# A change to a kernel

A Trainium2 kernel in raw Bass. Each change is traced through the code before it is run; then its result is given, and at the end why.

## The inputs

From the reference program:

~~~python
kernel_name = 'mk_vit_tower_d1_tok_img768_r4_7be031'
~~~

The reference program's inputs, by name, type and shape:

~~~text
x: float32 [8, 3, 128, 128]
L0_tok_W: float32 [192, 768]
L0_tok_b: float32 [192]
L0_attn_wq: float32 [192, 192]
L0_attn_bq: float32 [192]
L0_attn_wk: float32 [192, 192]
L0_attn_bk: float32 [192]
L0_attn_wv: float32 [192, 192]
L0_attn_bv: float32 [192]
L0_attn_wo: float32 [192, 192]
L0_attn_bo: float32 [192]
L0_ffn_phi: float32 [192, 32, 32]
L0_ffn_scale: float32 [1]
L0_ffn_w1: float32 [32, 192, 768]
L0_ffn_b1: float32 [32, 768]
L0_ffn_w2: float32 [32, 768, 192]
L0_ffn_b2: float32 [32, 192]
~~~

## The kernel

This version passes the check below. Parts that the changes do not touch are left out, as marked.

~~~python
import concourse.bass as bass
from concourse import mybir
from contextlib import ExitStack
F32 = mybir.dt.float32
F32R = mybir.dt.float32r
ALU = mybir.AluOpType
ACT = mybir.ActivationFunctionType
AX = mybir.AxisListType
P = 128
B, L, D = 8, 64, 192
DC = D - P
NT = B * L // P
PK = 6
E, S, H = 32, 32, 768
HT = H // P
ROWS = S * B
EG = 4
NG = E // EG
GC = EG * S
# ... lines 20 to 25 stand in the diff
    ctx = ExitStack()
    with ctx:
        def sb(name, shape, dt=F32):
            return ctx.enter_context(nc.sbuf_tensor(name, shape, dt))
        def sem(name):
            return ctx.enter_context(nc.semaphore(name))
        rawA = sb("rawA", [P, EG, H + HT * D + HT])
        rawC = sb("rawC", [DC, EG, H])
        w1h = sb("w1h", [P, 2, H], F32R)
        w1l = sb("w1l", [P, 2, H], F32R)
        w1c = sb("w1c", [P, 2, H], F32R)
        w2s = sb("w2s", [P, 2, HT, 2 * D], F32R)
        xABh = sb("xABh", [P, EG, ROWS], F32R)
# ... lines 39 to 46 left out
        eog = sb("eog", [P, B, D])
        cws = sb("cws", [P, NT, GC])
        cwT = sb("cwT", [P, NT * P])
        dwn = sb("dwn", [P, NT, GC])
        pe_exp = sb("pe_exp", [P, NT, E * S])
        gate = sb("gate", [P, NT, E])
        gexp = sb("gexp", [P, NT, E])
        gateT = sb("gateT", [E, NT * P])
        xnp = sb("xnp", [P, B, D + DC])
        ident = sb("ident", [P, P])
        ones = sb("ones", [P, P])
        mhalf = sb("mhalf", [P, E * S // P])
        h = sb("h", [P, NT, D])
# ... lines 60 to 66 stand in the diff
        bqk_c = sb("bqk_c", [DC, 2])
        phA = sb("phA", [P, E * S])
        phC = sb("phC", [DC, E * S])
        scl = sb("scl", [P, 1])
        b2s = sb("b2s", [E, D])
        st = sb("st", [P, NT, 6])
        mv = sb("mv", [P, NT, 2])
        ve = sb("ve", [P, NT])
        rstd = sb("rstd", [P, NT])
        rve = sb("rve", [P, NT])
        pw = sb("pw", [P, NT, 2])
        pwr = sb("pwr", [P, NT, 2])
        f2n = sb("f2n", [P, NT])
        pss = sb("pss", [P, E * S // P])
        pinv = sb("pinv", [P, E * S // P])
# ... lines 82 to 84 left out
        mE = sb("mE", [P, NT, E])
        nM = sb("nM", [P, NT])
        tE = sb("tE", [P, NT, E])
        sE = sb("sE", [P, NT, E])
        rE = sb("rE", [P, NT, E])
        uE = sb("uE", [P, NT, E])
        uS = sb("uS", [P, NT])
        ru = sb("ru", [P, NT])
        xTs = pe_exp[:, 0:3, :].rearrange("p a n -> p (a n)").rearrange("p (k t) -> p k t", k=PK)
        phsq = pe_exp[:, 3, :]
        wtk = eog[:, 0:PK, :]
        qA, kA = hf[:, 0:512], hf[:, 512:1024]
        qC, kC = hf[0:DC, 1024:1536], hf[0:DC, 1536:2048]
        yA, yC = hf[:, 2048:2560], hf[0:DC, 2560:3072]
        phsqC = hf[0:DC, 2048:3072]
        dsc = phsq.rearrange("p (c n) -> p c n", n=P)
        phAh, phAl = (hh[:, a, 0:4, :].rearrange("p t r -> p (t r)") for a in range(2))
        phCs = hl[:, 0, 0:4, :].rearrange("p t r -> p (t r)")
        uABh, uABl, uCh, uCl = (x[:, 0:2, :].rearrange("p a r -> p (a r)") for x in (xABh, xABl, xCh, xCl))
        prob = cws
        probT = cwT
        R = ctx.enter_context(nc.psum_tensor("R", [P, 4, 512], F32))
        EO = ctx.enter_context(nc.psum_tensor("EO", [P, 2, 512], F32))
        Y = ctx.enter_context(nc.psum_tensor("Y", [P, 2, 512], F32))
        G = 3
        tok_in, bias_in, attn_in, phi_in, b2_in = (sem(n) for n in ("tok_in", "bias_in", "attn_in", "phi_in", "b2_in"))
        w1_in = [sem(f"w1_in{s}") for s in range(EG)]
        w2_in = [sem(f"w2_in{s}") for s in range(EG)]
        eo_in = [sem(f"eo_in{s}") for s in range(EG)]
        out_done = sem("out_done")
        const_up, id_up = sem("const_up"), sem("id_up")
        tok_mm, ve_up, rstd_up, xn1_up = (sem(n) for n in ("tok_mm", "ve_up", "rstd_up", "xn1_up"))
# ... lines 117 to 123 stand in the diff
        lg_mm, lgm_up, lge_up, nM_up, tE_up, rE_up, gate_up, gT_mm, gT_up = (
            sem(n) for n in ("lg_mm", "lgm_up", "lge_up", "nM_up", "tE_up", "rE_up", "gate_up", "gT_mm", "gT_up"))
        link_s = sem("dve_link")
        w1_hi, w1_lo, w2_hi, w2_lo = (sem(n) for n in ("w1_hi", "w1_lo", "w2_hi", "w2_lo"))
        f1_bank, gelu_bank, h_hi, h_hi1, h_lo = (sem(n) for n in ("f1_bank", "gelu_bank", "h_hi", "h_hi1", "h_lo"))
        f2_bank, eo_cp, eo_add = (sem(n) for n in ("f2_bank", "eo_cp", "eo_add"))
        cws_up, cwT_mm, cwT_up, comb = (sem(n) for n in ("cws_up", "cwT_mm", "cwT_up", "comb"))
        dwn_up = sem("dwn_up")
        sl_mm, sl_hi, sl_lo = (sem(n) for n in ("sl_mm", "sl_hi", "sl_lo"))
        block = ctx.enter_context(nc.Block())
        def wait(eng, s, value):
            if not isinstance(value, int) or value > 0:
                eng.wait_ge(s, value)
        def groups(eng, body):
            body(0, True, False)
            with eng.Fori(1, NG - 1) as j:
                body(j, False, False)
            body(NG - 1, False, True)
        def load(slot, e):
            nc.sync.dma_start(rawA[:, slot, 0:H], wA[bass.ds(e, 1), :, 0:H]).then_inc(w1_in[slot], 16)
            nc.sync.dma_start(rawC[:, slot, :], wC[bass.ds(e, 1), :, :]).then_inc(w1_in[slot], 16)
            nc.sync.dma_start(rawA[:, slot, H:], wA[bass.ds(e, 1), :, H:]).then_inc(w2_in[slot], 16)
        def hidden(par, k):
            at = (par * HT + 2 * k) * ROWS
            return hf[:, at:at + 2 * ROWS].rearrange("p (t r) -> p t r", t=2)
        def slot_bank(q):
            return R[:, (G, 0, 1, 2)[q], :].rearrange("p (b n) -> p n b", b=4)
# ... lines 151 to 162 stand in the diff
            sp.dma_start(phC[:, :], phi[P:D, :]).then_inc(phi_in, 16)
# ... lines 164 to 170 stand in the diff
            sp.dma_start(bqk[:, :], bqkAB).then_inc(attn_in, 16)
            sp.dma_start(bqk_c[:, :], bqkC).then_inc(attn_in, 16)
            for e in range(EG):
                load(e, e)
            sp.dma_start(b2s[:, :], b2).then_inc(b2_in, 16)
            def body(j, first, last):
                for i in range(EG):
                    e = j * EG + i
                    for r in range(2):
                        sp.wait_ge(eo_add, e * 2 + (r + 1))
                        if i == 0 and r == 0:
                            wait(sp, comb, j)
                        at = S * i + SB * r
                        sp.dma_start(eog[at:at + SB, :, :], eot[:, r, :]).then_inc(eo_in[i], 16)
                    if not last:
                        sp.wait_ge(w1_lo, e + 1)
                        sp.wait_ge(w2_lo, e + 1)
                        sp.wait_ge(gelu_bank, e * 3 + 3)
                        load(i, e + EG)
            groups(sp, body)
            for t in range(2):
                sp.wait_ge(fin_up, t + 1)
                sp.dma_start(out_v[:, 2 * t:2 * t + 2, :], xn[:, 2 * t:2 * t + 2, :]).then_inc(out_done, 16)
            sp.wait_ge(out_done, 32)
        @block.gpsimd
        def _(pool):
            nc.gpsimd.memset(ident[:, :], 0.0).then_inc(id_up, 1)
            nc.gpsimd.memset(ones[:, :], 1.0).then_inc(const_up, 1)
            nc.gpsimd.memset(mhalf[:, :], -0.5).then_inc(const_up, 1)
            pool.wait_ge(id_up, 1)
            nc.gpsimd.affine_select(out=ident[:, :], in_=ident[:, :], compare_op=ALU.not_equal, fill=1.0, base=0,
                                    pattern=[[-1, P]], channel_multiplier=1).then_inc(id_up, 1)
            nc.gpsimd.memset(prob[:, :, :], 0.0).then_inc(const_up, 1)
            nc.gpsimd.memset(xnp[:, :, :], 0.0).then_inc(const_up, 1)
            pool.wait_ge(const_up, 4)
            pool.wait_ge(phss_up, 1)
            nc.gpsimd.tensor_tensor(pinv[:, :], pss[:, :], mhalf[:, :], ALU.pow).then_inc(pinv_up, 1)
# ... lines 208 to 228 stand in the diff
                return nc.gpsimd.tensor_tensor(
# ... lines 230 to 238 stand in the diff
                    if i == 0:
                        wait(pool, cwT_mm, j)
                        for t in range(NT):
                            x = weights(cws, j, t, gexp)
                        x.then_inc(cws_up, 1)
                    if i == 1 and not last:
                        pool.wait_ge(sl_mm, j * 4 + 4)
                        for t in range(NT):
                            weights(dwn, j + 1, t, rE).then_inc(dwn_up, 1)
            groups(pool, body)
        @block.scalar
        def _(act):
            act.wait_ge(phi_in, 32)
            nc.scalar.activation(phsq, phA[:, :], ACT.Square)
            nc.scalar.activation(phsqC, phC[:, :], ACT.Square).then_inc(phsq_up, 1)
            def w1_split(e, par, slot, grp):
                act.wait_ge(w1_in[slot], grp * 32 + 32)
                wait(act, f1_bank, (e - 2) * 3 + 3 if not isinstance(e, int) or e >= 2 else 0)
                nc.scalar.activation(w1h[:, par, :], rawA[:, slot, 0:H], ACT.Copy).then_inc(w1_hi, 1)
                nc.scalar.activation(w1c[0:DC, par, :], rawC[:, slot, :], ACT.Copy).then_inc(w1_hi, 1)
            def w2_split(e, par, slot, grp):
                act.wait_ge(w2_in[slot], grp * 16 + 16)
                wait(act, f2_bank, (e - 2) * 2 + 2 if not isinstance(e, int) or e >= 2 else 0)
                nc.scalar.activation(w2s[:, par, :, 0:D],
                                     rawA[:, slot, H:H + HT * D].rearrange("p (t d) -> p t d", t=HT),
                                     ACT.Copy).then_inc(w2_hi, 1)
            def gelu(n, par, slot, grp):
                act.wait_ge(w2_in[slot], grp * 16 + 16)
                wait(act, h_lo, (n - 2) * 3 + 3 if not isinstance(n, int) or n >= 2 else 0)
                for k in range(3):
                    act.wait_ge(f1_bank, n * 3 + (k + 1))
                    for m in range(2):
                        t = 2 * k + m
                        at = par * HT * ROWS + t * ROWS
                        g = nc.scalar.activation(hf[:, at:at + ROWS], R[:, k, m * ROWS:(m + 1) * ROWS], ACT.Gelu,
                                                 bias=rawA[:, slot, H + HT * D + t:H + HT * D + t + 1])
                    g.then_inc(gelu_bank, 1)
                act.wait_ge(gelu_bank, n * 3 + 2)
                wait(act, f2_bank, (n - 2) * 2 + 2 if not isinstance(n, int) or n >= 2 else 0)
                nc.scalar.activation(hh[:, par, 2:4, :], hidden(par, 1), ACT.Copy).then_inc(h_hi1, 1)
            def slots_hi(jj):
                for q in range(4):
# ... lines 281 to 290 stand in the diff
                    act.wait_ge(attn_in, 64)
                    act.wait_ge(phss_mm, 1)
                act.wait_ge(qk_mm, t + 1)
                nc.scalar.activation(qA[:, c], R[:, t, 0:P], ACT.Identity, bias=bqk[:, 0:1])
                nc.scalar.activation(qC[:, c], R[0:DC, t, P:2 * P], ACT.Identity, bias=bqk_c[:, 0:1])
                nc.scalar.activation(kA[:, c], R[:, t, 2 * P:3 * P], ACT.Identity, bias=bqk[:, 1:2])
                nc.scalar.activation(kC[:, c], R[0:DC, t, 3 * P:4 * P], ACT.Identity,
                                     bias=bqk_c[:, 1:2]).then_inc(qk_up, 1)
            def exps(t):
                act.wait_ge(nmx_up, t + 1)
                act.wait_ge(const_up, 4)
                for a in range(2):
                    r = slice(L * a, L * a + L)
                    x = nc.scalar.activation(prob[r, t, L * a:L * a + L], R[r, t, L * a:L * a + L], ACT.Exp,
                                             bias=nmx[r, t:t + 1], accum_out=asum[r, t:t + 1])
                x.then_inc(exp_up, 1)
            def pT(t):
                act.wait_ge(pT_mm, t + 1)
                nc.scalar.activation(probT[:, P * t:P * t + P], R[:, t, P:2 * P], ACT.Copy).then_inc(pT_up, 1)
            def yT(t):
                c = slice(P * t, P * t + P)
                act.wait_ge(y_mm, t + 1)
                nc.scalar.activation(yA[:, c], R[:, t, 2 * P:3 * P], ACT.Copy)
# ... lines 314 to 322 stand in the diff
            def logits(t):
                act.wait_ge(lgm_up, t + 1)
# ... lines 325 to 335 stand in the diff
            nc.scalar.activation(gateT[:, :], EO[0:E, 0, :], ACT.Copy).then_inc(gT_up, 1)
            gelu(0, 0, 0, 0)
            def body(j, first, last):
                for i in range(EG):
                    e = j * EG + i
                    more = not (last and i == EG - 1)
                    if not (last and i >= EG - 2):
                        w1_split(e + 2, i % 2, (i + 2) % EG, j + (i + 2) // EG)
                    if more:
                        gelu(e + 1, (i + 1) % 2, (i + 1) % EG, j + (i + 1) // EG)
                    if more:
                        w2_split(e + 1, (i + 1) % 2, (i + 1) % EG, j + (i + 1) // EG)
                    for r in range(2):
                        act.wait_ge(f2_bank, e * 2 + (r + 1))
                        wait(act, eo_add, e * 2 + (r - 1))
                        nc.scalar.activation(eol[:, r, :], EO[:, r, D:2 * D], ACT.Copy).then_inc(eo_cp, 1)
                        if r == 0:
                            if i == 1:
                                act.wait_ge(cwT_mm, j + 1)
                                wait(act, comb, j)
                                nc.scalar.activation(cwT[:, :], R[:, G, :], ACT.Copy).then_inc(cwT_up, 1)
# ... lines 357 to 360 left out
        def _(dve):
            links = [0]
            def link(ins):
                links[0] += 1
                ins.then_inc(link_s, 1)
                dve.wait_ge(link_s, links[0])
            def w1_split(e, par, slot, grp):
                dve.wait_ge(w1_hi, e * 2 + 1)
                nc.vector.tensor_tensor(w1l[:, par, :], rawA[:, slot, 0:H], w1h[:, par, :].bitcast(F32), ALU.subtract)
                dve.wait_ge(w1_hi, e * 2 + 2)
                nc.vector.tensor_tensor(w1c[DC:P, par, :], rawC[:, slot, :], w1c[0:DC, par, :].bitcast(F32),
                                        ALU.subtract).then_inc(w1_lo, 1)
            def w2_split(e, par, slot, grp):
                dve.wait_ge(w2_hi, e + 1)
                nc.vector.tensor_tensor(w2s[:, par, :, D:2 * D],
                                        rawA[:, slot, H:H + HT * D].rearrange("p (t d) -> p t d", t=HT),
                                        w2s[:, par, :, 0:D].bitcast(F32), ALU.subtract).then_inc(w2_lo, 1)
            def h_split(n, par):
                wait(dve, f2_bank, (n - 2) * 2 + 2 if not isinstance(n, int) or n >= 2 else 0)
# ... lines 380 to 382 left out
                def lo(k):
                    nc.vector.tensor_tensor(hl[:, par, 2 * k:2 * k + 2, :], hidden(par, k),
                                            hh[:, par, 2 * k:2 * k + 2, :].bitcast(F32), ALU.subtract).then_inc(h_lo, 1)
                hi(0)
                dve.wait_ge(h_hi, n * 2 + 1)
                lo(0)
                hi(2)
                dve.wait_ge(h_hi1, n + 1)
                lo(1)
                dve.wait_ge(h_hi, n * 2 + 2)
                lo(2)
            def slots_lo(jj):
                for q in range(4):
                    hi, lo = ((xABh, xABl), (xCh, xCl))[q % 2]
# ... lines 397 to 405 stand in the diff
            def norm1(t):
# ... lines 407 to 418 stand in the diff
                    r = slice(L * a, L * a + L)
                    x = nc.vector.tensor_reduce(nmx[r, t:t + 1], R[r, t, L * a:L * a + L], AX.X, ALU.max, negate=True)
                x.then_inc(nmx_up, 1)
            def probs(t):
                dve.wait_ge(exp_up, t + 1)
                link(nc.vector.reciprocal(arec[:, t:t + 1], asum[:, t:t + 1]))
                nc.vector.tensor_scalar(prob[:, t, :], prob[:, t, :], arec[:, t:t + 1], None,
# ... lines 426 to 433 stand in the diff
                link(nc.vector.reciprocal(rve[:, t:t + 1], pw[:, t, 0:1]))
                nc.vector.tensor_scalar(pw[:, t, 1:2], mv[:, t, 1:2], rve[:, t:t + 1], L2_EPS2 / D, ALU.mult,
                                        ALU.max).then_inc(pw_up, 1)
            def norm2(t):
                dve.wait_ge(pwr_up, t + 1)
                link(nc.vector.tensor_scalar(f2n[:, t:t + 1], pwr[:, t, 0:1], pwr[:, t, 1:2], float(D) ** -0.5,
                                             ALU.mult, ALU.mult))
                nc.vector.tensor_scalar(xn[:, t, :], h[:, t, :], mv[:, t, 0:1], f2n[:, t:t + 1], ALU.subtract,
                                        ALU.mult).then_inc(xn2_up, 1)
            def bc(x):
# ... lines 444 to 449 stand in the diff
                                        ALU.subtract).then_inc(lgm_up, 1)
                nc.vector.tensor_reduce(nM[:, t:t + 1], mE[:, t, :], AX.X, ALU.max, negate=True).then_inc(nM_up, 1)
            def sums(t):
                dve.wait_ge(lge_up, t + 1)
# ... lines 454 to 471 stand in the diff
                                        ALU.subtract).then_inc(phl_up, 1)
# ... lines 473 to 499 stand in the diff
            link(nc.vector.tensor_reduce(uS[:, :], uE[:, :, :], AX.X, ALU.add))
            link(nc.vector.reciprocal(ru[:, :], uS[:, :]))
# ... lines 502 to 507 stand in the diff
                for i in range(EG):
                    e = j * EG + i
                    more = not (last and i == EG - 1)
                    if not (last and i >= EG - 2):
                        w1_split(e + 2, i % 2, (i + 2) % EG, j + (i + 2) // EG)
                    if more:
                        h_split(e + 1, (i + 1) % 2)
                    if more and i != 2:
                        w2_split(e + 1, (i + 1) % 2, (i + 1) % EG, j + (i + 1) // EG)
                    for r in range(2):
                        dve.wait_ge(eo_cp, e * 2 + (r + 1))
                        if not (first and i == 0):
                            dve.wait_ge(eo_in[(i - 1) % EG], (j + 1 if i else j) * EO_IN)
                        nc.vector.tensor_tensor(eot[:, r, :], EO[:, r, 0:D], eol[:, r, :], ALU.add).then_inc(eo_add, 1)
                        if r == 0 and i == 2:
                            if not last:
                                slots_lo(j + 1)
                            w2_split(e + 1, (i + 1) % 2, (i + 1) % EG, j + (i + 1) // EG)
            groups(dve, body)
            dve.wait_ge(comb, NG)
            for t in range(2):
                nc.vector.tensor_tensor(xn[:, 2 * t:2 * t + 2, :],
                                        Y[:, t, 0:2 * D].rearrange("p (a d) -> p a d", a=2),
                                        h[:, 2 * t:2 * t + 2, :], ALU.add).then_inc(fin_up, 1)
        @block.tensor
        def _(pe):
            mm = nc.tensor.matmul
            pe.wait_ge(phsq_up, 1)
            pe.wait_ge(const_up, 4)
            for c in range(E * S // P):
# ... lines 538 to 561 stand in the diff
                pe.wait_ge(attn_in, 64)
                for w in range(2):
                    at = 2 * P * w
                    mm(R[:, t, at:at + P], wat[:, w, 0:P], xT2[:, 0, c], start=True, stop=False)
                    mm(R[:, t, at:at + P], watC[:, w, 0:P], xT2[0:DC, 1, c], start=False, stop=True)
                    mm(R[0:DC, t, at + P:at + 2 * P], wat[:, w, P:D], xT2[:, 0, c], start=True, stop=False)
                    x = mm(R[0:DC, t, at + P:at + 2 * P], watC[:, w, P:D], xT2[0:DC, 1, c], start=False, stop=True)
# ... lines 569 to 576 stand in the diff
                mm(R[:, t, 0:P], qA[:, c], kA[:, c], start=True, stop=False)
                mm(R[:, t, 0:P], qC[:, c], kC[:, c], start=False, stop=True).then_inc(sc_mm, 1)
            def pT(t):
                pe.wait_ge(prob_up, t + 1)
                nc.tensor.transpose(R[:, t, P:2 * P], prob[:, t, :], ident[:, :]).then_inc(pT_mm, 1)
            def yT(t):
                c = slice(P * t, P * t + P)
                pe.wait_ge(pT_up, t + 1)
                pe.wait_ge(v_up, t + 1)
                mm(R[:, t, 2 * P:3 * P], v[:, t, 0:P], probT[:, c], start=True, stop=True)
                mm(R[0:DC, t, 3 * P:4 * P], v[:, t, P:D], probT[:, c], start=True, stop=True).then_inc(y_mm, 1)
# ... lines 588 to 600 stand in the diff
                pe.wait_ge(xnT_up, t + 1)
                wait(pe, lgm_up, t - 1)
                for a in range(2):
                    bank = logit_banks(t)[:, a, :]
                    n = slice(512 * a, 512 * a + 512)
                    mm(bank, uABh[:, c], phAh[:, n], start=True, stop=False)
                    mm(bank, uABh[:, c], phAl[:, n], start=False, stop=False)
                    mm(bank, uABl[:, c], phAh[:, n], start=False, stop=False)
                    mm(bank, uCh[:, c], phCs[:, n], start=False, stop=False)
# ... lines 610 to 619 stand in the diff
                    part = (slice(0, P), slice(P, 2 * P))[q % 2]
                    if q == 0:
                        wait(pe, cwT_up, jj)
                    else:
                        wait(pe, gelu_bank, jj * 12 + (q - 3))
                    for b in range(4):
                        bi = 4 * (q // 2) + b
                        x = mm(R[:, (G, 0, 1, 2)[q], GC * b:GC * b + GC], xnp[:, bi, part],
                               dwn[:, bi // 2, :], start=True, stop=True)
                    x.then_inc(sl_mm, 1)
            def f1(n, par, slot):
                pe.wait_ge(w1_lo, n + 1)
                for k in range(3):
                    wait(pe, gelu_bank, (n - 1) * 3 + (k + 1) if not isinstance(n, int) or n >= 1 else 0)
                    for m in range(2):
                        t = 2 * k + m
                        c = slice(P * t, P * t + P)
                        o = R[:, k, m * ROWS:(m + 1) * ROWS]
                        mm(o, w1h[:, par, c], xABh[:, slot, :], start=True, stop=False)
                        mm(o, w1h[:, par, c], xABl[:, slot, :], start=False, stop=False)
                        mm(o, w1l[:, par, c], xABh[:, slot, :], start=False, stop=False)
                        mm(o, w1c[:, par, c], xCh[:, slot, :], start=False, stop=False)
                        x = mm(o, w1c[:, par, c], xCl[:, slot, :], start=False, stop=True)
                    x.then_inc(f1_bank, 1)
            def f2(e, par, r):
# ... lines 645 to 647 left out
                wait(pe, eo_add, e * 2 + (r - 1))
                for t in range(HT):
                    rows = slice(P * r, P * r + P)
                    mm(EO[:, r, 0:2 * D], hh[:, par, t, rows], w2s[:, par, t, :], start=(t == 0), stop=False)
                    x = mm(EO[:, r, 0:D], hl[:, par, t, rows], w2s[:, par, t, 0:D], start=False, stop=(t == HT - 1))
                x.then_inc(f2_bank, 1)
            def combine(j, last):
# ... lines 655 to 657 left out
                for b in range(B):
                    half, at = L * (b % 2), D * ((b // 2) % 2)
                    x = mm(Y[half:half + L, b // 4, at:at + D], cwT[:, L * b:L * b + L], eog[:, b, :],
                           start=False, stop=last, skip_group_check=True)
                x.then_inc(comb, 1)
            pe.wait_ge(xnp_up, B)
            pe.wait_ge(lgm_up, NT)
            slots(0)
            pe.wait_ge(gate_up, 1)
            for t in range(NT):
                nc.tensor.transpose(EO[0:E, 0, P * t:P * t + P], gate[:, t, :], ident[:, :]).then_inc(gT_mm, 1)
# ... lines 669 to 672 left out
            for t in range(NT):
                mm(Y[:, t // 2, D * (t % 2):D * (t % 2) + D], gateT[:, P * t:P * t + P], b2s[:, :],
                   start=(t % 2 == 0), stop=False, skip_group_check=True)
            def body(j, first, last):
                for i in range(EG):
# ... lines 678 to 685 left out
                    if i == 1:
                        pe.wait_ge(cws_up, j + 1)
                        pe.wait_ge(sl_lo, j * 4 + 4)
                        for t in range(NT):
                            x = nc.tensor.transpose(R[:, G, P * t:P * t + P], cws[:, t, :], ident[:, :])
# ... lines 691 to 696 left out
_INS = ["xT", "wtokT", "rowbias", "wattnAB", "wattnC", "bqkAB", "bqkC", "phi", "scale", "b2", "wA", "wC"]
def kernel(**inputs):
    import numpy as np
    import concourse.bacc as bacc
    from concourse.bass_utils import run_bass_kernel_spmd
    def t(name):
        return np.asarray(inputs[name])
    x = t("x").reshape(B, 3, L, 2, P).transpose(4, 1, 3, 0, 2).reshape(P, PK, B * L)
    wtok = t("L0_tok_W").T.reshape(PK, P, D).transpose(1, 0, 2)
    attn = np.stack([t(f"L0_attn_w{c}").T for c in "qkvo"], axis=1)
    bqk = np.stack([t("L0_attn_bq"), t("L0_attn_bk")], axis=1)
    w1, b1, w2 = t("L0_ffn_w1"), t("L0_ffn_b1"), t("L0_ffn_w2")
    w2p = w2.reshape(E, HT, P, D).transpose(0, 2, 1, 3).reshape(E, P, HT * D)
    b1p = b1.reshape(E, HT, P).transpose(0, 2, 1)
# ... lines 711 to 717 stand in the diff
        "bqkC": bqk[P:],
        "phi": t("L0_ffn_phi").reshape(D, E * S),
        "scale": t("L0_ffn_scale"),
        "b2": t("L0_ffn_b2"),
        "wA": np.concatenate([w1[:, :P, :], w2p, b1p], axis=2),
        "wC": w1[:, P:, :],
    }
    arrays = {k: np.ascontiguousarray(a) for k, a in arrays.items()}
    nc = bacc.Bacc("TRN2", target_bir_lowering=False, num_devices=1)
    args = [nc.dram_tensor(f"{k}_dram", arrays[k].shape, mybir.dt.from_np(arrays[k].dtype), kind="ExternalInput").ap()
            for k in _INS]
    args.append(nc.dram_tensor("out_dram", (B, L, D), F32, kind="ExternalOutput").ap())
    vit_block(nc, *args)
    r = run_bass_kernel_spmd(nc, [{f"{k}_dram": arrays[k] for k in _INS}], core_ids=[0])
    return r.results[0]["out_dram"]
~~~

## The check

Each version is built for the chip and then run in the instruction-level simulator with its race detector on. The run must end, and the outputs must be finite and agree with the reference within bounds. A version can fail by a data race, a semaphore race, a deadlock, NaN or inf, wrong values, a read of memory that it has not written, or a refusal by the build. The simulator fills memory that was never written with NaN and refuses most reads of bytes that still belong to an earlier tile.

## Change 1, to the kernel above

~~~diff
--- before.py
+++ after.py
@@ -20,6 +20,7 @@
 EO_IN = 2 * 16
 LN_EPS = 1e-5
 L2_EPS2 = 1e-24
+TILE_US = 8.0
 SB = S // 2
 def vit_block(nc, xT, wtokT, rowbias, wattnAB, wattnC, bqkAB, bqkC, phi, scale, b2, wA, wC, out):
     out_v = out.rearrange("b l d -> (b l) d").rearrange("(t p) d -> p t d", p=P)
@@ -60,7 +61,7 @@
         xn = sb("xn", [P, NT, D])
         xT2 = sb("xT2", [P, 2, NT * P])
         v = sb("v", [P, NT, D])
-        rb = sb("rb", [P, 3, D])
+        rb = sb("rb", [1, 3, D])
         wat = sb("wat", [P, 4, D])
         watC = sb("watC", [DC, 4, D])
         bqk = sb("bqk", [P, 2])
@@ -117,7 +118,7 @@
         t1_mm, x1T_up, qk_mm, v_mm, qk_up, v_up = (sem(n) for n in ("t1_mm", "x1T_up", "qk_mm", "v_mm", "qk_up", "v_up"))
         sc_mm, nmx_up, exp_up, prob_up, pT_mm, pT_up = (sem(n) for n in ("sc_mm", "nmx_up", "exp_up", "prob_up", "pT_mm", "pT_up"))
         y_mm, y_up, o_mm, h2_up, pw_up, pwr_up = (sem(n) for n in ("y_mm", "y_up", "o_mm", "h2_up", "pw_up", "pwr_up"))
-        hb_up, xn2_up, t2_mm, xnT_up, xnp_up, fin_up = (sem(n) for n in ("hb_up", "xn2_up", "t2_mm", "xnT_up", "xnp_up", "fin_up"))
+        h_up, xn2_up, t2_mm, xnT_up, xnp_up, fin_up = (sem(n) for n in ("h_up", "xn2_up", "t2_mm", "xnT_up", "xnp_up", "fin_up"))
         phsq_up, phss_mm, phss_up, pinv_up, dsc_up, dsc_mm, phin_up = (
             sem(n) for n in ("phsq_up", "phss_mm", "phss_up", "pinv_up", "dsc_up", "dsc_mm", "phin_up"))
         phh_up, phl_up, xnh_up = (sem(n) for n in ("phh_up", "phl_up", "xnh_up"))
@@ -151,12 +152,12 @@
         def images(x, half):
             return x[:, :, :].rearrange("p e (s b) -> p (e s) b", b=B)[:, :, 4 * half:4 * half + 4]
         def logit_banks(t):
-            return Y[:, :, :] if t % 2 == 0 else R[:, t - 1:t + 1, :]
+            return Y[:, :, :] if t % 2 == 0 else EO[:, :, :]
         def wave(*stages):
-            for step in range(NT + max(lag for _, lag in stages)):
-                for stage, lag in stages:
-                    if 0 <= step - lag < NT:
-                        stage(step - lag)
+            turns = [(lag + t * TILE_US, stage, t) for stage, lag, tiles in stages for t in tiles]
+            for _, stage, t in sorted(turns, key=lambda turn: turn[0]):
+                stage(t)
+        all_tiles, once = range(NT), range(1)
         @block.sync
         def _(sp):
             sp.dma_start(phA[:, :], phi[0:P, :]).then_inc(phi_in, 16)
@@ -164,7 +165,7 @@
             sp.dma_start(wtk, wtokT).then_inc(tok_in, 16)
             for a in range(2):
                 sp.dma_start(xTs[:, 3 * a:3 * a + 3, :], xT[:, 3 * a:3 * a + 3, :]).then_inc(tok_in, 16)
-            sp.dma_start(rb[:, :, :], rowbias.partition_broadcast(P)).then_inc(bias_in, 16)
+            sp.dma_start(rb[:, :, :], rowbias).then_inc(bias_in, 16)
             sp.dma_start(scl[:, :], scale.partition_broadcast(P)).then_inc(bias_in, 16)
             sp.dma_start(wat[:, :, :], wattnAB).then_inc(attn_in, 16)
             sp.dma_start(watC[:, :, :], wattnC).then_inc(attn_in, 16)
@@ -208,21 +209,18 @@
             def pow1(t):
                 pool.wait_ge(ve_up, t + 1)
                 nc.gpsimd.tensor_tensor(rstd[:, t:t + 1], ve[:, t:t + 1], mhalf[:, 0:1], ALU.pow).then_inc(rstd_up, 1)
+                pool.wait_ge(rstd_up, t + 1)
             def pow2(t):
                 pool.wait_ge(pw_up, t + 1)
                 nc.gpsimd.tensor_tensor(pwr[:, t, :], pw[:, t, :], mhalf[:, 0:2], ALU.pow).then_inc(pwr_up, 1)
+                pool.wait_ge(pwr_up, t + 1)
             def spread(t):
                 pool.wait_ge(xn2_up, t + 1)
                 for a in range(2):
                     r = slice(L * a, L * a + L)
-                    if a:
-                        pool.wait_ge(xnp_up, 2 * t + a)
-                    else:
-                        pool.wait_ge(pwr_up, min(t + 2, NT))
                     nc.gpsimd.tensor_copy(xnp[r, 2 * t + a, 0:D], xn[r, t, :])
                     nc.gpsimd.tensor_copy(xnp[r, 2 * t + a, D:], xn[r, t, P:D]).then_inc(xnp_up, 1)
-                pool.wait_ge(xnp_up, 2 * t + 2)
-            wave((pow1, 0), (pow2, 3), (spread, 4))
+                    pool.wait_ge(xnp_up, 2 * t + a + 1)
             def experts_of(x, j, t):
                 return x[:, t, bass.ds(j * EG, EG)].unsqueeze(2).broadcast_to([P, EG, S])
             def weights(dst, j, t, scales):
@@ -230,9 +228,12 @@
                     dst[:, t, :].rearrange("p (e s) -> p e s", s=S),
                     pe_exp[:, t, bass.ds(j * GC, GC)].rearrange("p (e s) -> p e s", s=S),
                     experts_of(scales, j, t), ALU.mult)
-            for t in range(NT):
+            def first_dwn(t):
                 pool.wait_ge(rE_up, t + 1)
                 weights(dwn, 0, t, rE).then_inc(dwn_up, 1)
+                pool.wait_ge(dwn_up, t + 1)
+            wave((pow1, 1.1, all_tiles), (pow2, 13.3, all_tiles), (spread, 14.8, all_tiles),
+                 (first_dwn, 24.6, all_tiles))
             pool.wait_ge(gate_up, 1)
             def body(j, first, last):
                 for i in range(2):
@@ -281,10 +282,17 @@
                     x = (xABh, xCh)[q % 2]
                     act.wait_ge(sl_mm, jj * 4 + (q + 1))
                     nc.scalar.activation(images(x, q // 2), slot_bank(q), ACT.Copy).then_inc(sl_hi, 1)
+            def tokens(t):
+                act.wait_ge(tok_mm, t + 1)
+                nc.scalar.activation(h[:, t, :], R[:, t, 0:D], ACT.Copy).then_inc(h_up, 1)
+            def values(t):
+                act.wait_ge(v_mm, t + 1)
+                nc.scalar.activation(v[:, t, :], EO[:, t % 2, 2 * P:2 * P + D], ACT.Copy).then_inc(v_up, 1)
             def x1T(t):
                 act.wait_ge(t1_mm, t + 1)
-                nc.scalar.activation(xT2[:, 0, P * t:P * t + P], EO[:, 0, 0:P], ACT.Copy)
-                nc.scalar.activation(xT2[0:DC, 1, P * t:P * t + P], EO[0:DC, 0, P:2 * P], ACT.Copy).then_inc(x1T_up, 1)
+                nc.scalar.activation(xT2[:, 0, P * t:P * t + P], EO[:, t % 2, 0:P], ACT.Copy)
+                nc.scalar.activation(xT2[0:DC, 1, P * t:P * t + P], EO[0:DC, t % 2, P:2 * P],
+                                     ACT.Copy).then_inc(x1T_up, 1)
             def qk(t):
                 c = slice(P * t, P * t + P)
                 if t == 0:
@@ -314,9 +322,9 @@
                 nc.scalar.activation(yC[:, c], R[0:DC, t, 3 * P:4 * P], ACT.Copy).then_inc(y_up, 1)
             def xnT(t):
                 act.wait_ge(t2_mm, t + 1)
-                nc.scalar.activation(uABh[:, P * t:P * t + P], EO[:, 1, 0:P], ACT.Copy)
-                nc.scalar.activation(uCh[:, P * t:P * t + P], EO[:, 1, P:2 * P], ACT.Copy).then_inc(xnh_up, 1)
-            def phi_hi():
+                nc.scalar.activation(uABh[:, P * t:P * t + P], R[:, t, 2 * P:3 * P], ACT.Copy)
+                nc.scalar.activation(uCh[:, P * t:P * t + P], R[:, t, 3 * P:4 * P], ACT.Copy).then_inc(xnh_up, 1)
+            def phi_hi(_):
                 act.wait_ge(phin_up, 1)
                 nc.scalar.activation(phAh, phA[:, :], ACT.Copy)
                 nc.scalar.activation(phCs[0:DC, :], phC[:, :], ACT.Copy).then_inc(phh_up, 1)
@@ -325,11 +333,11 @@
                 nc.scalar.activation(pe_exp[:, t, :], pe_exp[:, t, :], ACT.Exp).then_inc(lge_up, 1)
                 act.wait_ge(nM_up, t + 1)
                 nc.scalar.activation(tE[:, t, :], mE[:, t, :], ACT.Exp, bias=nM[:, t:t + 1]).then_inc(tE_up, 1)
-            def first_weights(t):
-                (lambda: w1_split(0, 0, 0, 0), lambda: w2_split(0, 0, 0, 0), lambda: w1_split(1, 1, 1, 0),
-                 lambda: None)[t]()
-            wave((x1T, 0), (exps, 1), (lambda t: phi_hi() if t == 1 else None, 0), (qk, 0), (pT, 1), (yT, 1),
-                 (xnT, 2), (logits, 2), (first_weights, 1))
+            wave((tokens, 0.2, all_tiles), (x1T, 2.9, all_tiles), (qk, 5.3, all_tiles), (values, 6.3, all_tiles),
+                 (exps, 7.6, all_tiles), (phi_hi, 8.6, once), (pT, 9.4, all_tiles), (yT, 10.4, all_tiles),
+                 (xnT, 15.7, all_tiles), (logits, 21.8, all_tiles),
+                 (lambda _: w1_split(0, 0, 0, 0), 13.0, once), (lambda _: w1_split(1, 1, 1, 0), 18.7, once),
+                 (lambda _: w2_split(0, 0, 0, 0), 27.0, once))
             nc.scalar.preload_act_table(ACT.Gelu)
             slots_hi(0)
             act.wait_ge(gT_mm, NT)
@@ -397,9 +405,8 @@
                     dve.wait_ge(sl_hi, jj * 4 + (q + 1))
                     nc.vector.tensor_tensor(images(lo, q // 2), slot_bank(q), images(hi, q // 2).bitcast(F32),
                                             ALU.subtract).then_inc(sl_lo, 1)
-            def tokens(t):
-                dve.wait_ge(tok_mm, t + 1)
-                link(nc.vector.tensor_tensor(h[:, t, :], R[:, t, 0:D], rb[:, 0, :], ALU.add))
+            def stats1(t):
+                dve.wait_ge(h_up, t + 1)
                 link(nc.vector.bn_stats(st[:, t, :], h[:, t, :]))
                 link(nc.vector.bn_aggr(mv[:, t, :], st[:, t, :]))
                 nc.vector.tensor_scalar(ve[:, t:t + 1], mv[:, t, 1:2], LN_EPS, None, ALU.add).then_inc(ve_up, 1)
@@ -407,12 +414,6 @@
                 dve.wait_ge(rstd_up, t + 1)
                 nc.vector.tensor_scalar(xn[:, t, :], h[:, t, :], mv[:, t, 0:1], rstd[:, t:t + 1], ALU.subtract,
                                         ALU.mult).then_inc(xn1_up, 1)
-            def hbias(t):
-                dve.wait_ge(xn1_up, t + 1)
-                nc.vector.tensor_tensor(h[:, t, :], h[:, t, :], rb[:, 2, :], ALU.add).then_inc(hb_up, 1)
-            def vbias(t):
-                dve.wait_ge(v_mm, t + 1)
-                nc.vector.tensor_tensor(v[:, t, :], EO[:, 0, 2 * P:2 * P + D], rb[:, 1, :], ALU.add).then_inc(v_up, 1)
             def score_max(t):
                 dve.wait_ge(sc_mm, t + 1)
                 for a in range(2):
@@ -426,8 +427,7 @@
                                         ALU.mult).then_inc(prob_up, 1)
             def residual(t):
                 dve.wait_ge(o_mm, t + 1)
-                dve.wait_ge(hb_up, t + 1)
-                link(nc.vector.tensor_tensor(h[:, t, :], EO[:, 1, 2 * P:2 * P + D], h[:, t, :], ALU.add))
+                link(nc.vector.tensor_tensor(h[:, t, :], R[:, t, 0:D], h[:, t, :], ALU.add))
                 link(nc.vector.bn_stats(st[:, t, :], h[:, t, :]))
                 link(nc.vector.bn_aggr(mv[:, t, :], st[:, t, :]))
                 link(nc.vector.tensor_scalar(pw[:, t, 0:1], mv[:, t, 1:2], LN_EPS, None, ALU.add))
@@ -444,6 +444,8 @@
                 return x.unsqueeze(2).broadcast_to([P, E, S])
             def less_max(t):
                 lg = logit_banks(t).rearrange("p a (e s) -> p (a e) s", s=S)
+                if t == 0:
+                    dve.wait_ge(tok_mm, NT)
                 dve.wait_ge(lg_mm, t + 1)
                 link(nc.vector.tensor_reduce(mE[:, t, :], lg, AX.X, ALU.max))
                 nc.vector.tensor_tensor(pe_exp[:, t, :].rearrange("p (e s) -> p e s", s=S), lg, bc(mE[:, t, :]),
@@ -454,18 +456,18 @@
                 link(nc.vector.tensor_reduce(sE[:, t, :], pe_exp[:, t, :].rearrange("p (e s) -> p e s", s=S), AX.X,
                                              ALU.add))
                 nc.vector.reciprocal(rE[:, t, :], sE[:, t, :]).then_inc(rE_up, 1)
-            def phi_diagonals():
+            def phi_diagonals(_):
                 dve.wait_ge(pinv_up, 1)
                 dve.wait_ge(id_up, 2)
                 for c in range(E * S // P):
                     nc.vector.tensor_scalar(dsc[:, c, :], ident[:, :], pinv[:, c:c + 1], scl[:, 0:1], ALU.mult,
                                             ALU.mult).then_inc(dsc_up, 1)
-            def phi_scale():
+            def phi_scale(_):
                 dve.wait_ge(dsc_mm, E * S // P)
                 flat = Y[:, :, :].rearrange("p a n -> p (a n)")
                 nc.vector.tensor_tensor(phA[:, :], flat, phA[:, :], ALU.mult)
                 nc.vector.tensor_tensor(phC[:, :], flat[0:DC, :], phC[:, :], ALU.mult).then_inc(phin_up, 1)
-            def phi_lo():
+            def phi_lo(_):
                 dve.wait_ge(phh_up, 1)
                 nc.vector.tensor_tensor(phAl, phA[:, :], phAh.bitcast(F32), ALU.subtract)
                 nc.vector.tensor_tensor(phCs[DC:P, :], phC[:, :], phCs[0:DC, :].bitcast(F32),
@@ -473,27 +475,17 @@
             def xnT_lo(t):
                 c = slice(P * t, P * t + P)
                 dve.wait_ge(xnh_up, t + 1)
-                nc.vector.tensor_tensor(uABl[:, c], EO[:, 1, 0:P], uABh[:, c].bitcast(F32), ALU.subtract)
-                nc.vector.tensor_tensor(uCl[:, c], EO[:, 1, P:2 * P], uCh[:, c].bitcast(F32),
+                nc.vector.tensor_tensor(uABl[:, c], R[:, t, 2 * P:3 * P], uABh[:, c].bitcast(F32), ALU.subtract)
+                nc.vector.tensor_tensor(uCl[:, c], R[:, t, 3 * P:4 * P], uCh[:, c].bitcast(F32),
                                         ALU.subtract).then_inc(xnT_up, 1)
-            def first_weights(t):
-                (lambda: None, lambda: w1_split(0, 0, 0, 0), lambda: w2_split(0, 0, 0, 0),
-                 lambda: w1_split(1, 1, 1, 0))[t]()
             dve.wait_ge(phss_mm, 1)
             nc.vector.tensor_scalar(pss[:, :], Y[:, 0, 0:E * S // P], L2_EPS2, None, ALU.max).then_inc(phss_up, 1)
             dve.wait_ge(bias_in, 32)
-            tokens(0)
-            tokens(1)
-            norm1(0)
-            wave((lambda t: phi_diagonals() if t == 0 else None, 0),
-                 (score_max, 1), (probs, 1),
-                 (lambda t: tokens(t + 2) if t + 2 < NT else None, 0),
-                 (lambda t: norm1(t + 1) if t + 1 < NT else None, 0),
-                 (hbias, 0),
-                 (vbias, 0),
-                 (lambda t: phi_scale() if t == 0 else None, 0),
-                 (xnT_lo, 2), (residual, 1), (lambda t: phi_lo() if t == 0 else None, 1), (norm2, 1),
-                 (less_max, 2), (sums, 2), (first_weights, 1))
+            wave((stats1, 0.5, all_tiles), (norm1, 1.8, all_tiles), (phi_diagonals, 2.5, once), (phi_scale, 5.0, once),
+                 (score_max, 7.1, all_tiles), (probs, 8.4, all_tiles), (phi_lo, 10.5, once),
+                 (residual, 11.8, all_tiles), (norm2, 14.1, all_tiles), (xnT_lo, 16.2, all_tiles),
+                 (less_max, 19.2, all_tiles), (sums, 23.0, all_tiles),
+                 (lambda _: w1_split(0, 0, 0, 0), 14.8, once), (lambda _: w1_split(1, 1, 1, 0), 18.8, once))
             dve.wait_ge(tE_up, NT)
             dve.wait_ge(rE_up, NT)
             link(nc.vector.tensor_tensor(uE[:, :, :], sE[:, :, :], tE[:, :, :], ALU.mult))
@@ -502,6 +494,7 @@
             rub = ru[:, :].unsqueeze(2).broadcast_to([P, NT, E])
             nc.vector.tensor_tensor(gate[:, :, :], uE[:, :, :], rub, ALU.mult)
             nc.vector.tensor_tensor(gexp[:, :, :], tE[:, :, :], rub, ALU.mult).then_inc(gate_up, 1)
+            w2_split(0, 0, 0, 0)
             slots_lo(0)
             h_split(0, 0)
             def body(j, first, last):
@@ -538,24 +531,27 @@
                 mm(Y[:, 0, c:c + 1], phsq[:, P * c:P * c + P], ones[:, 0:1], start=True, stop=False)
                 x = mm(Y[:, 0, c:c + 1], phsqC[:, P * c:P * c + P], ones[0:DC, 0:1], start=False, stop=True)
             x.then_inc(phss_mm, 1)
+            def bias(bank, k):
+                return mm(bank, ones[0:1, :], rb[0:1, k, :], start=False, stop=True)
             def tok(t):
                 for k in range(PK):
-                    x = mm(R[:, t, 0:D], xTs[:, k, P * t:P * t + P], wtk[:, k, :], start=(k == 0), stop=(k == PK - 1))
-                x.then_inc(tok_mm, 1)
+                    mm(R[:, t, 0:D], xTs[:, k, P * t:P * t + P], wtk[:, k, :], start=(k == 0), stop=False)
+                if t == 0:
+                    pe.wait_ge(bias_in, 32)
+                bias(R[:, t, 0:D], 0).then_inc(tok_mm, 1)
             def transposes(bank, src, t, done):
                 nc.tensor.transpose(bank[:, 0:P], src[:, t, 0:P], ident[:, :])
                 nc.tensor.transpose(bank[0:DC, P:2 * P], src[:, t, P:D], ident[:, :]).then_inc(done, 1)
-            def norm_rows(t):
-                if t == 0:
-                    pe.wait_ge(phss_up, 1)
-                    for c8 in range(E * S // P):
-                        pe.wait_ge(dsc_up, c8 + 1)
-                        mm(Y[:, c8 // 4, P * (c8 % 4):P * (c8 % 4) + P], ones[:, :], dsc[:, c8, :],
-                           start=True, stop=True).then_inc(dsc_mm, 1)
+            def norm_rows(_):
+                pe.wait_ge(phss_up, 1)
+                for c in range(E * S // P):
+                    pe.wait_ge(dsc_up, c + 1)
+                    mm(Y[:, c // 4, P * (c % 4):P * (c % 4) + P], ones[:, :], dsc[:, c, :],
+                       start=True, stop=True).then_inc(dsc_mm, 1)
             def t1(t):
                 pe.wait_ge(xn1_up, t + 1)
-                wait(pe, v_up, t)
-                transposes(EO[:, 0, :], xn, t, t1_mm)
+                wait(pe, v_up, t - 1)
+                transposes(EO[:, t % 2, 0:2 * P], xn, t, t1_mm)
             def qk(t):
                 c = slice(P * t, P * t + P)
                 pe.wait_ge(x1T_up, t + 1)
@@ -569,8 +565,10 @@
                 x.then_inc(qk_mm, 1)
             def vv(t):
                 c = slice(P * t, P * t + P)
-                mm(EO[:, 0, 2 * P:2 * P + D], xT2[:, 0, c], wat[:, 2, :], start=True, stop=False)
-                mm(EO[:, 0, 2 * P:2 * P + D], xT2[0:DC, 1, c], watC[:, 2, :], start=False, stop=True).then_inc(v_mm, 1)
+                bank = EO[:, t % 2, 2 * P:2 * P + D]
+                mm(bank, xT2[:, 0, c], wat[:, 2, :], start=True, stop=False)
+                mm(bank, xT2[0:DC, 1, c], watC[:, 2, :], start=False, stop=False)
+                bias(bank, 1).then_inc(v_mm, 1)
             def scores(t):
                 c = slice(P * t, P * t + P)
                 pe.wait_ge(qk_up, t + 1)
@@ -588,13 +586,14 @@
             def proj(t):
                 c = slice(P * t, P * t + P)
                 pe.wait_ge(y_up, t + 1)
-                wait(pe, xnT_up, t)
-                mm(EO[:, 1, 2 * P:2 * P + D], yA[:, c], wat[:, 3, :], start=True, stop=False)
-                mm(EO[:, 1, 2 * P:2 * P + D], yC[:, c], watC[:, 3, :], start=False, stop=True).then_inc(o_mm, 1)
+                bank = R[:, t, 0:D]
+                mm(bank, yA[:, c], wat[:, 3, :], start=True, stop=False)
+                mm(bank, yC[:, c], watC[:, 3, :], start=False, stop=False)
+                bias(bank, 2).then_inc(o_mm, 1)
             def t2(t):
                 pe.wait_ge(xn2_up, t + 1)
-                mm(EO[DC:P, 1, P:2 * P], xn[:, t, P:D], ident[:, :], start=True, stop=True)
-                transposes(EO[:, 1, :], xn, t, t2_mm)
+                mm(R[DC:P, t, 3 * P:4 * P], xn[:, t, P:D], ident[:, :], start=True, stop=True)
+                transposes(R[:, t, 2 * P:4 * P], xn, t, t2_mm)
             def logits(t):
                 c = slice(P * t, P * t + P)
                 pe.wait_ge(phl_up, 1)
@@ -610,10 +609,9 @@
                     x = mm(bank, uCl[:, c], phCs[:, n], start=False, stop=True)
                 x.then_inc(lg_mm, 1)
             pe.wait_ge(tok_in, 48)
-            tok(0)
-            tok(1)
-            wave((t1, 0), (scores, 1), (lambda t: tok(t + 2) if t + 2 < NT else None, 0), (norm_rows, 0),
-                 (qk, 0), (pT, 1), (vv, 0), (t2, 2), (yT, 1), (proj, 1), (logits, 2))
+            wave((tok, -3.0, range(NT - 1)), (tok, -13.0, range(NT - 1, NT)), (t1, 2.3, all_tiles), (norm_rows, 3.0, once), (qk, 3.4, all_tiles),
+                 (vv, 5.1, all_tiles), (scores, 6.5, all_tiles), (pT, 9.0, all_tiles), (yT, 9.8, all_tiles),
+                 (proj, 10.9, all_tiles), (t2, 14.9, all_tiles), (logits, 16.8, all_tiles))
             def slots(jj):
                 pe.wait_ge(dwn_up, jj * NT + NT)
                 for q in range(4):
@@ -711,7 +709,7 @@
     arrays = {
         "xT": x,
         "wtokT": wtok,
-        "rowbias": np.stack([t("L0_tok_b"), t("L0_attn_bv"), t("L0_attn_bo")]),
+        "rowbias": np.stack([t("L0_tok_b"), t("L0_attn_bv"), t("L0_attn_bo")])[None],
         "wattnAB": attn[:P],
         "wattnC": attn[P:],
         "bqkAB": bqk[:P],
~~~

### Trace

1. The diff, in order.
- `TILE_US = 8.0` is new.
- `rb` shrinks from `[P, 3, D]` to `[1, 3, D]`.
- `hb_up` becomes `h_up`.
- `logit_banks` for odd t moves from `R[:, t-1:t+1, :]` to `EO[:, :, :]`.
- `wave` now sorts turns by `lag + t * TILE_US`.
- The `rb` DMA loses its broadcast; the host `rowbias` gains `[None]`.
- Pool: `pow1`, `pow2`, `spread` wait on their own increments, and `first_dwn` joins the wave.
- ACT: `tokens` (R to `h`) and `values` (EO bank t%2 to `v`) are new; `x1T` reads EO bank t%2; `xnT` reads `R[:, t, 2P:4P]`; `phi_hi` and the first weight splits are re-placed.
- DVE: `stats1` replaces `tokens`; `hbias` and `vbias` go; `residual` reads `R[:, t, 0:D]`; `less_max(0)` waits `tok_mm` NT; `xnT_lo` reads R; `w2_split(0)` moves after the gate.
- PE: `bias` matmuls are new; `t1` and `vv` use EO bank t%2, with `wait(pe, v_up, t - 1)`; `proj` and `t2` use `R[:, t]`; the wave is re-timed, with two `tok` entries.

2. Bias operands. `mm(bank, ones[0:1, :], rb[0:1, k, :], start=False, stop=True)` has K=1, M=128, N=192. The host array is (1, 3, 192), matching `rb`. `pe.wait_ge(bias_in, 32)` at t == 0 covers both DMAs on that semaphore, so `rb` has landed. `ones` is covered by PE's `pe.wait_ge(const_up, 4)`. The matmul closes a group opened just before it in the same columns, so it accumulates. Legal and ordered.

3. PE order from the lags: tok0 -3.0, t1(0) 2.3, norm_rows 3.0, qk0 3.4, tok1 5.0, vv0 5.1, scores0 6.5, pT0 9.0, yT0 9.8, t1(1) 10.3, proj0 10.9, tok3 11.0, qk1 11.4, tok2 13.0, vv1 13.1, scores1 14.5, t2(0) 14.9, logits0 16.8, pT1 17.0, yT1 17.8, t1(2) 18.3, proj1 18.9, qk2 19.4, vv2 21.1, scores2 22.5, t2(1) 22.9, logits1 24.8, pT2 25.0, yT2 25.8, t1(3) 26.3, proj2 26.9, qk3 27.4, vv3 29.1, and so on.

4. Question: tok(3) is issued before tok(2), yet ACT `tokens(2)` waits `tok_mm` >= 3, which tok(3) meets. Does it read `R[:, 2, 0:D]` too early? ACT order near it: values1 14.3, exps1 15.6, xnT0 15.7, tokens2 16.2. `values(1)` waits `v_mm` >= 2, raised by vv(1), which PE issues after tok(2). The Trainium skill's TensorE page says matmuls start and complete in program order, so tok(2) has landed by then. The misnumbered semaphore is covered by another wait. `tokens(3)` waits 4, which is also sound.

5. Reuse of R. `qk(t)` overwrites bank t after `x1T_up`; ACT ran `tokens(t)` before `x1T(t)`. `proj(t)` writes columns 0:192 after `y_up`, which follows ACT's `pT(t)` read of P:2P and, through `exps`, its read of 0:P. `t2(t)` writes 2P:4P after `xn2_up`, which follows `residual(t)`, hence proj, hence `yT`'s reads. `residual` overwrites `h` after `norm1` has read it: it waits `o_mm`, which PE raises in `proj(t)` after its wait for `norm1`'s `xn1_up` in `t1(t)`. These close.

6. Deadlock. The labels give every wait an earlier producer: tokens 0.2, stats1 0.5, pow1 1.1, norm1 1.8, t1 2.3, x1T 2.9, PE qk 3.4, ACT qk 5.3, scores 6.5, score_max 7.1, exps 7.6, probs 8.4, pT 9.0 then 9.4, yT 9.8 then 10.4, proj 10.9, residual 11.8, pow2 13.3, norm2 14.1, t2 14.9, xnT 15.7, xnT_lo 16.2, logits 16.8, less_max 19.2, ACT logits 21.8, sums 23.0, first_dwn 24.6. The phi chain runs 2.5, 3.0, 5.0, 8.6, 10.5. DVE's `w1_split` calls at 14.8 and 18.8 follow ACT's at 13.0 and 18.7. `less_max(0)` needs the fourth tok, at 13.0. No cycle.

7. `pe_exp` aliasing. `xTs` lies in `pe_exp[:, 0:3]`; `less_max(0)` now waits `tok_mm` >= NT before its first write there. Closed by that line.

8. EO reuse between t1/vv pairs. `t1(2)` rewrites bank 0 after `v_up` >= 1, i.e. values(0); `t1(3)` rewrites bank 1 after `v_up` >= 2, i.e. values(1). ACT's x1T reads precede its values reads. Between tiles of one parity this closes.

9. EO now also holds logits(1), in both banks. First side: does logits(1) at 24.8 overwrite vv(2) in bank 0 before values(2) reads it? logits(1) waits `xnT_up` >= 2, from xnT_lo(1), which waits xnT(1) on ACT at 23.7, issued behind values(2) at 22.3. ACT is strict FIFO, so this side closes.

10. Second side: is `EO[:, 1, :]` left alone until `less_max(1)` has read it? The next PE writer after logits(1) is t1(3) at 26.3: `transposes(EO[:, t % 2, 0:2 * P], xn, t, t1_mm)`, t = 3, bank 1, columns 0:256. Its waits are `xn1_up` >= 4 and `v_up` >= 2.
DVE order here: xnT_lo1 24.2, probs2 24.4, stats1(3) 24.5, norm1(3) 25.8, less_max1 27.2. The fourth `xn1_up` comes from norm1(3), issued before `less_max(1)`. `v_up` >= 2 was met long before.

11. Could an intervening PE wait give the order? pT(2) waits `prob_up` >= 3 (DVE 24.4); yT(2) waits `pT_up` >= 3 (ACT 25.4) and `v_up` >= 3 (ACT 22.3). All precede less_max(1). `logits` waits `lgm_up` >= t-1, but the first such wait covering tile 1 is logits(3), at 40.8. Nothing makes t1(3) wait for `lgm_up` >= 2.
So `less_max(1)`, which reads all of EO twice (the max and the subtract), and t1(3), which writes 256 columns of EO bank 1, are unordered. They are also a PE write and a DVE read of one bank and quadrant, which the Trainium skill's PSUM page says collide in hardware.

12. Further on: x1T(3), vv(3) and values(3) use the same bank with no order against less_max(1) either. The even tiles' Y banks are safe: logits(2) waits `lgm_up` >= 1. logits(3) rewrites EO after `lgm_up` >= 2 and, through xnT(3), after values(3).

13. Weighing. The certain fault is the missing order between less_max(1)'s reads and t1(3)'s writes of `EO[:, 1, 0:256]`; no wait closes it on any schedule. Spoiled logits of tile 1 would be its consequence in values, but the race detector meets the unordered pair first. The swapped tok order is harmless. Forecast: a data race on EO bank 1.

Verdict before the run: it fails with a data race (chance of passing: 4 in 100).

### Result

The version failed with a data race.

~~~text
PsumBankConflict: PSUM bank conflict (core 0): PE WRITE(EO) and the earlier DVE READ(EO) both use PSUM bank 5, partitions 0-31, and nothing orders them: the earlier instruction is DVE instruction #71 and engine PE is only synchronized with DVE instructions through #70.
Prior Instruction I-1225 : DVE TensorReduce wait:S[lg_mm]>=2 out=[dt.float32@mE_set+32:[[128, 128], [1, 32]]] in=[dt.float32@EO_set:[[1024, 128], [32, 32], [1, 32]]] op=AluOpType.max axis=AxisListType.X  update:S[dve_link]++1
Current Instruction I-1883 :  PE Matmult wait:S[v_up]>=2 out=[dt.float32@EO_set+512:[[1024, 128], [1, 128]]] in=[dt.float32@ident_set:[[128, 128], [1, 128]], dt.float32@xn_set+576:[[768, 128], [1, 128]]] start_tensor_calc=True stop_tensor_calc=True is_transpose=True tile_size=(128, 128) tile_position=(0, 0) 
~~~

## Trying a fix

Steps 10 and 11 found this fault. The message's PE transpose into `EO_set+512`, bank 5, waiting `v_up` >= 2, is `t1(3)`; DVE #71, waiting `lg_mm` >= 2, is the reduce in `less_max(1)`. The repair must make `t1(3)` wait for `lgm_up` >= 2.

~~~diff
--- before.py
+++ after.py
@@ -552,4 +552,6 @@
                 pe.wait_ge(xn1_up, t + 1)
                 wait(pe, v_up, t - 1)
+                if t == NT - 1:
+                    pe.wait_ge(lgm_up, 2)
                 transposes(EO[:, t % 2, 0:2 * P], xn, t, t1_mm)
             def qk(t):
~~~

The second `lgm_up` comes from the subtract in `less_max(1)`, behind its linked reduce, so both reads of EO precede `t1(3)`. The new risk is a deadlock: `less_max(1)` needs `logits(1)`, issued on PE before `t1(3)`, and the DVE turns before it, up to `norm1(3)`, need only PE work placed before 26.3. No cycle results. The gate transposes and `logits(3)` already wait on `lgm_up`. A later fault hidden by this one remains possible. Chance of passing: 88 in 100.

The patched version passed the check.

The run confirms that `t1(3)` can wait for `lgm_up` >= 2 without a deadlock, and no second fault shows; the patched version was not run on a chip. The patch cures the fault with just the missing order. The try's "must" is too strong: placing the odd tiles' logits where every later access is already ordered would also remove the fault. It gives up the overlap of `less_max(1)` with `t1(3)` and with the PE work queued behind it, while the odd tiles' logits stay in EO. No other printed place needs the same wait.

## Why change 1 failed

The deciding rule is in the message and on the Trainium skill's PSUM page: two engines may not touch one bank and quadrant unordered. By that page an overlap on a chip raises `PSUM_COLLISION` and mostly gives the reader wrong data; not run. Before the change, EO carried no logits: tile 1's lay in `R[:, 0:2, :]`, and `t1` wrote only `EO[:, 0, :]`, so no later `t1` could reach them.

The trace in hindsight. The forecast was right, and steps 10 and 11 decided it.

Step 12 is partly false: it puts `values(3)` among accesses with "no order against less_max(1) either". On ACT, `logits(1)` falls at 21.8 + 8 = 29.8 and waits `lgm_up` >= 2 through `act.wait_ge(lgm_up, t + 1)`. `values(3)` falls at 6.3 + 24 = 30.3, behind it, so it is ordered. The claim holds for x1T(3) at 26.9 and vv(3) at 29.1. In the patched version both are ordered too: vv(3) follows `t1(3)` on PE, and x1T(3) waits `t1_mm` >= 4.

The patched version keeps the swapped `tok` order and the one-row bias matmuls, which settles those doubts in the simulator.

To carry over. When a buffer is moved into PSUM banks that another pipelined stage uses, check for each later access by another engine to the same bank and quadrant, reads included, that one of its waits, or an earlier wait on its engine, is raised by the last read of the moved data or after it, since a wait met by the instruction just before that read does not cover the read.
